# Scores pipeline of the second attention: tensor-engine issue order, earlier look-ahead of the next tile's head scores, and the release conditions of the xs and ex slots

A Trainium2 kernel in raw Bass, reviewed for correctness before it was run.

## The reference

~~~python
import numpy as np
import jax
import jax.numpy as jnp
def _softmax(x, axis=-1):
    return jax.nn.softmax(x, axis=axis)
def _gelu(x):
    return jax.nn.gelu(x, approximate=True)
def _silu(x):
    return jax.nn.silu(x)
def _sigmoid(x):
    return jax.nn.sigmoid(x)
def _layernorm(x, axis=-1, eps=1e-05):
    m = jnp.mean(x, axis=axis, keepdims=True)
    v = jnp.var(x, axis=axis, keepdims=True)
    return (x - m) / jnp.sqrt(v + eps)
def _scatter_add(tgt, idx, src, axis=0):
    return tgt.at[idx].add(src)
def _segment_sum(src, seg, n):
    return jax.ops.segment_sum(src, seg, n)
kernel_name = 'mk_seq_postln_d2_jaxref_r8_acc20f'
def setup_inputs(seed: int=0):
    np.random.seed(seed)
    _w = jnp.asarray
    def _L0_attn_setup():
        import math
        import jax, jax.numpy as jnp
        import numpy as np
        N_HEADS = 16
        THETA = 10000.0
        def _rope_cos_sin(S, head_dim):
            half = head_dim // 2
            inv_freq = 1.0 / THETA ** (jnp.arange(half, dtype=jnp.float32) / half)
            t = jnp.arange(S, dtype=jnp.float32)
            freqs = t[:, None] * inv_freq[None, :]
            return (jnp.cos(freqs), jnp.sin(freqs))
        def _apply_rope(x, cos, sin):
            half = x.shape[-1] // 2
            x1, x2 = (x[..., :half], x[..., half:])
            c = cos[None, None, :, :]
            s = sin[None, None, :, :]
            return jnp.concatenate([x1 * c - x2 * s, x1 * s + x2 * c], axis=-1)
        key = jax.random.key(seed)
        k1, k2, k3 = jax.random.split(key, 3)
        B, S, D = (4, 256, 128)
        x = jax.random.normal(k1, (B, S, D), dtype=jnp.float32)
        w_qkv = jax.random.normal(k2, (3 * D, D), dtype=jnp.float32) * (1.0 / math.sqrt(D))
        w_out = jax.random.normal(k3, (D, D), dtype=jnp.float32) * (1.0 / math.sqrt(D))
        return {'x': x, 'w_qkv': w_qkv, 'w_out': w_out}
    _L0_attn_in = _L0_attn_setup()
    def _L0_ffn_setup():
        import jax, jax.numpy as jnp
        import numpy as np
        D_IN, D_HID = (128, 512)
        def _ternary(key, shape):
            return jax.random.randint(key, shape, -1, 2).astype(jnp.float32)
        def _tlin(x, w, s):
            return jnp.einsum('bsi,oi->bso', x, w) * s
        key = jax.random.key(seed)
        ks = jax.random.split(key, 12)
        inv = lambda fan: 1.0 / np.sqrt(fan).astype(np.float32)
        return {'x': jax.random.normal(ks[0], (4, 256, D_IN), dtype=jnp.float32), 'w1_w': _ternary(ks[1], (D_HID, D_IN)), 'w1_s': jax.random.uniform(ks[2], (D_HID,), dtype=jnp.float32) * inv(D_IN), 'w2_w': _ternary(ks[3], (D_HID, D_IN)), 'w2_s': jax.random.uniform(ks[4], (D_HID,), dtype=jnp.float32) * inv(D_IN), 'h1_w': _ternary(ks[5], (D_HID, D_HID)), 'h1_s': jax.random.uniform(ks[6], (D_HID,), dtype=jnp.float32) * inv(D_HID), 'h2_w': _ternary(ks[7], (D_HID, D_HID)), 'h2_s': jax.random.uniform(ks[8], (D_HID,), dtype=jnp.float32) * inv(D_HID), 'w3_w': _ternary(ks[9], (D_IN, D_HID)), 'w3_s': jax.random.uniform(ks[10], (D_IN,), dtype=jnp.float32) * inv(D_HID)}
    _L0_ffn_in = _L0_ffn_setup()
    def _L1_attn_setup():
        import jax, jax.numpy as jnp
        import numpy as np
        B, N, DIM = (4, 128, 128)
        H, DH = (16, 64)
        NUM_MEM = 4
        TOPK = 64
        QK_SCALE = 10.0
        def l2norm(t, eps=1e-12):
            return t / jnp.clip(jnp.linalg.norm(t, axis=-1, keepdims=True), eps)
        key = jax.random.key(seed)
        ks = jax.random.split(key, 12)
        s = 0.02
        inp = {'x': jax.random.normal(ks[0], (B, N, DIM), dtype=jnp.float32), 'Wq': jax.random.normal(ks[1], (DIM, H * DH), dtype=jnp.float32) * s, 'Wk': jax.random.normal(ks[2], (DIM, H * DH), dtype=jnp.float32) * s, 'Wv': jax.random.normal(ks[3], (DIM, H * DH), dtype=jnp.float32) * s, 'W_pre_th': jax.random.normal(ks[4], (H, H), dtype=jnp.float32) * (1.0 / H) ** 0.5, 'W_post_th': jax.random.normal(ks[5], (H, H), dtype=jnp.float32) * (1.0 / H) ** 0.5, 'mem_k': jax.random.normal(ks[6], (H, NUM_MEM, DH), dtype=jnp.float32), 'mem_v': jax.random.normal(ks[7], (H, NUM_MEM, DH), dtype=jnp.float32), 'head_scale_params': jnp.ones((1, H, 1, 1), dtype=jnp.float32), 'Wg': jax.random.normal(ks[8], (DIM, H * DH), dtype=jnp.float32) * s, 'bg': jnp.ones((H * DH,), dtype=jnp.float32), 'Wo': jax.random.normal(ks[9], (H * DH, DIM), dtype=jnp.float32) * s}
        return inp
    _L1_attn_in = _L1_attn_setup()
    def _L1_ffn_setup():
        import jax, jax.numpy as jnp
        import numpy as np
        DIM = 128
        HID = 64
        N_EXPERTS = 16
        TOP_K = 4
        key = jax.random.key(seed)
        ks = jax.random.split(key, 8)
        s = 0.02
        x = jax.random.normal(ks[0], (2, 128, DIM), dtype=jnp.float32)
        gate_w = jax.random.normal(ks[1], (N_EXPERTS, DIM), dtype=jnp.float32) * s
        w1 = jax.random.normal(ks[2], (N_EXPERTS, HID, DIM), dtype=jnp.float32) * s
        w3 = jax.random.normal(ks[3], (N_EXPERTS, HID, DIM), dtype=jnp.float32) * s
        w2 = jax.random.normal(ks[4], (N_EXPERTS, DIM, HID), dtype=jnp.float32) * s
        sw1 = jax.random.normal(ks[5], (HID, DIM), dtype=jnp.float32) * s
        sw3 = jax.random.normal(ks[6], (HID, DIM), dtype=jnp.float32) * s
        sw2 = jax.random.normal(ks[7], (DIM, HID), dtype=jnp.float32) * s
        return {'x': x, 'gate_w': gate_w, 'w1': w1, 'w3': w3, 'w2': w2, 'sw1': sw1, 'sw3': sw3, 'sw2': sw2}
    _L1_ffn_in = _L1_ffn_setup()
    _d = {'L0_attn_x': _L0_attn_in['x'], 'L0_attn_w_qkv': _L0_attn_in['w_qkv'], 'L0_attn_w_out': _L0_attn_in['w_out'], 'L0_ffn_w1_w': _L0_ffn_in['w1_w'], 'L0_ffn_w1_s': _L0_ffn_in['w1_s'], 'L0_ffn_w2_w': _L0_ffn_in['w2_w'], 'L0_ffn_w2_s': _L0_ffn_in['w2_s'], 'L0_ffn_h1_w': _L0_ffn_in['h1_w'], 'L0_ffn_h1_s': _L0_ffn_in['h1_s'], 'L0_ffn_h2_w': _L0_ffn_in['h2_w'], 'L0_ffn_h2_s': _L0_ffn_in['h2_s'], 'L0_ffn_w3_w': _L0_ffn_in['w3_w'], 'L0_ffn_w3_s': _L0_ffn_in['w3_s'], 'L1_attn_Wq': _L1_attn_in['Wq'], 'L1_attn_Wk': _L1_attn_in['Wk'], 'L1_attn_Wv': _L1_attn_in['Wv'], 'L1_attn_W_pre_th': _L1_attn_in['W_pre_th'], 'L1_attn_W_post_th': _L1_attn_in['W_post_th'], 'L1_attn_mem_k': _L1_attn_in['mem_k'], 'L1_attn_mem_v': _L1_attn_in['mem_v'], 'L1_attn_head_scale_params': _L1_attn_in['head_scale_params'], 'L1_attn_Wg': _L1_attn_in['Wg'], 'L1_attn_bg': _L1_attn_in['bg'], 'L1_attn_Wo': _L1_attn_in['Wo'], 'L1_ffn_gate_w': _L1_ffn_in['gate_w'], 'L1_ffn_w1': _L1_ffn_in['w1'], 'L1_ffn_w3': _L1_ffn_in['w3'], 'L1_ffn_w2': _L1_ffn_in['w2'], 'L1_ffn_sw1': _L1_ffn_in['sw1'], 'L1_ffn_sw3': _L1_ffn_in['sw3'], 'L1_ffn_sw2': _L1_ffn_in['sw2']}
    _x0 = _d['L0_attn_x']
    _d['L0_attn_x'] = jax.random.normal(jax.random.fold_in(jax.random.key(seed), 1), (8, 512, 128), dtype=_x0.dtype)
    del _x0
    return _d
def reference(L0_attn_x, L0_attn_w_qkv, L0_attn_w_out, L0_ffn_w1_w, L0_ffn_w1_s, L0_ffn_w2_w, L0_ffn_w2_s, L0_ffn_h1_w, L0_ffn_h1_s, L0_ffn_h2_w, L0_ffn_h2_s, L0_ffn_w3_w, L0_ffn_w3_s, L1_attn_Wq, L1_attn_Wk, L1_attn_Wv, L1_attn_W_pre_th, L1_attn_W_post_th, L1_attn_mem_k, L1_attn_mem_v, L1_attn_head_scale_params, L1_attn_Wg, L1_attn_bg, L1_attn_Wo, L1_ffn_gate_w, L1_ffn_w1, L1_ffn_w3, L1_ffn_w2, L1_ffn_sw1, L1_ffn_sw3, L1_ffn_sw2):
    def _L0_attn_ref(x, w_qkv, w_out):
        import math
        import jax, jax.numpy as jnp
        import numpy as np
        N_HEADS = 16
        THETA = 10000.0
        def _rope_cos_sin(S, head_dim):
            half = head_dim // 2
            inv_freq = 1.0 / THETA ** (jnp.arange(half, dtype=jnp.float32) / half)
            t = jnp.arange(S, dtype=jnp.float32)
            freqs = t[:, None] * inv_freq[None, :]
            return (jnp.cos(freqs), jnp.sin(freqs))
        def _apply_rope(x, cos, sin):
            half = x.shape[-1] // 2
            x1, x2 = (x[..., :half], x[..., half:])
            c = cos[None, None, :, :]
            s = sin[None, None, :, :]
            return jnp.concatenate([x1 * c - x2 * s, x1 * s + x2 * c], axis=-1)
        B, S, D = x.shape
        H = N_HEADS
        hd = D // H
        qkv = x @ w_qkv.T
        q, k, v = jnp.split(qkv, 3, axis=-1)
        def reshape(t):
            return t.reshape(B, S, H, hd).transpose(0, 2, 1, 3)
        q, k, v = (reshape(q), reshape(k), reshape(v))
        cos, sin = _rope_cos_sin(S, hd)
        q = _apply_rope(q.astype(jnp.float32), cos, sin).astype(x.dtype)
        k = _apply_rope(k.astype(jnp.float32), cos, sin).astype(x.dtype)
        scale = math.sqrt(hd)
        scores = jnp.einsum('bhsd,bhtd->bhst', q, k) / scale
        causal = jnp.tril(jnp.ones((S, S), dtype=bool))
        scores = jnp.where(causal[None, None], scores, -jnp.inf)
        attn = jax.nn.softmax(scores.astype(jnp.float32), axis=-1).astype(x.dtype)
        out = jnp.einsum('bhst,bhtd->bhsd', attn, v)
        out = out.transpose(0, 2, 1, 3).reshape(B, S, D)
        return out @ w_out.T
    def _L0_ffn_ref(x, w1_w, w1_s, w2_w, w2_s, h1_w, h1_s, h2_w, h2_s, w3_w, w3_s):
        import jax, jax.numpy as jnp
        import numpy as np
        D_IN, D_HID = (128, 512)
        def _ternary(key, shape):
            return jax.random.randint(key, shape, -1, 2).astype(jnp.float32)
        def _tlin(x, w, s):
            return jnp.einsum('bsi,oi->bso', x, w) * s
        h = jax.nn.silu(_tlin(x, w1_w, w1_s)) * _tlin(x, w2_w, w2_s)
        h = jax.nn.gelu(_tlin(h, h1_w, h1_s), approximate=False)
        h = jax.nn.gelu(_tlin(h, h2_w, h2_s), approximate=False)
        return _tlin(h, w3_w, w3_s)
    def _L1_attn_ref(x, Wq, Wk, Wv, W_pre_th, W_post_th, mem_k, mem_v, head_scale_params, Wg, bg, Wo):
        import jax, jax.numpy as jnp
        import numpy as np
        B, N, DIM = (4, 128, 128)
        H, DH = (16, 64)
        NUM_MEM = 4
        TOPK = 64
        QK_SCALE = 10.0
        def l2norm(t, eps=1e-12):
            return t / jnp.clip(jnp.linalg.norm(t, axis=-1, keepdims=True), eps)
        b, n, _ = x.shape
        q = (x @ Wq).reshape(b, n, H, DH).transpose(0, 2, 1, 3)
        k = (x @ Wk).reshape(b, n, H, DH).transpose(0, 2, 1, 3)
        v = (x @ Wv).reshape(b, n, H, DH).transpose(0, 2, 1, 3)
        mk = jnp.broadcast_to(mem_k[None], (b, H, NUM_MEM, DH))
        mv = jnp.broadcast_to(mem_v[None], (b, H, NUM_MEM, DH))
        k = jnp.concatenate([mk, k], axis=2)
        v = jnp.concatenate([mv, v], axis=2)
        q = l2norm(q)
        k = l2norm(k)
        dots = jnp.einsum('bhid,bhjd->bhij', q, k) * QK_SCALE
        dots = jnp.einsum('hg,bgij->bhij', W_pre_th, dots)
        mask_value = -jnp.finfo(dots.dtype).max
        j = n + NUM_MEM
        col_pos = jnp.arange(j) - NUM_MEM
        causal = jnp.arange(n)[:, None] < col_pos[None, :]
        dots = jnp.where(causal[None, None], mask_value, dots)
        top = jax.lax.top_k(dots, TOPK)[0]
        vk = top[..., -1:]
        dots = jnp.where(dots < vk, mask_value, dots)
        attn = jax.nn.softmax(dots, axis=-1)
        attn = jnp.einsum('hg,bgij->bhij', W_post_th, attn)
        out = jnp.einsum('bhij,bhjd->bhid', attn, v)
        out = out * head_scale_params
        out = out.transpose(0, 2, 1, 3).reshape(b, n, H * DH)
        gates = x @ Wg + bg
        out = out * jax.nn.sigmoid(gates)
        return out @ Wo
    def _L1_ffn_ref(x, gate_w, w1, w3, w2, sw1, sw3, sw2):
        import jax, jax.numpy as jnp
        import numpy as np
        DIM = 128
        HID = 64
        N_EXPERTS = 16
        TOP_K = 4
        bsz, seq_len, dim = x.shape
        xf = x.reshape(-1, dim)
        T = xf.shape[0]
        probs = jax.nn.softmax(xf @ gate_w.T, axis=-1)
        top_w, top_idx = jax.lax.top_k(probs, TOP_K)
        top_w = top_w / jnp.sum(top_w, axis=-1, keepdims=True)
        rows = jnp.arange(T)[:, None]
        combine = jnp.zeros((T, N_EXPERTS), dtype=xf.dtype).at[rows, top_idx].set(top_w)
        h1 = jnp.einsum('td,ehd->teh', xf, w1)
        h3 = jnp.einsum('td,ehd->teh', xf, w3)
        act = jax.nn.silu(h1) * h3
        eout = jnp.einsum('teh,edh->ted', act, w2)
        moe_out = jnp.einsum('ted,te->td', eout, combine)
        shared = jax.nn.silu(xf @ sw1.T) * (xf @ sw3.T) @ sw2.T
        return (moe_out + shared).reshape(bsz, seq_len, dim)
    x = L0_attn_x
    x = _layernorm(x + _L0_attn_ref(x, L0_attn_w_qkv, L0_attn_w_out), axis=-1)
    x = _layernorm(x + _L0_ffn_ref(x, L0_ffn_w1_w, L0_ffn_w1_s, L0_ffn_w2_w, L0_ffn_w2_s, L0_ffn_h1_w, L0_ffn_h1_s, L0_ffn_h2_w, L0_ffn_h2_s, L0_ffn_w3_w, L0_ffn_w3_s), axis=-1)
    x = _layernorm(x + _L1_attn_ref(x, L1_attn_Wq, L1_attn_Wk, L1_attn_Wv, L1_attn_W_pre_th, L1_attn_W_post_th, L1_attn_mem_k, L1_attn_mem_v, L1_attn_head_scale_params, L1_attn_Wg, L1_attn_bg, L1_attn_Wo), axis=-1)
    x = _layernorm(x + _L1_ffn_ref(x, L1_ffn_gate_w, L1_ffn_w1, L1_ffn_w3, L1_ffn_w2, L1_ffn_sw1, L1_ffn_sw3, L1_ffn_sw2), axis=-1)
    return x
_drawn_inputs = setup_inputs
def setup_inputs(seed=0):
    import zlib
    import numpy as np
    out = dict(_drawn_inputs(seed))
    spreads = {'L1_attn_head_scale_params': (1.0, 0.6), 'L1_attn_bg': (1.0, 0.6)}
    factors = {'L0_ffn_w1_w': 8.0,
     'L0_ffn_w1_s': 8.0,
     'L0_ffn_w2_w': 8.0,
     'L0_ffn_w2_s': 8.0,
     'L0_ffn_h1_w': 8.0,
     'L0_ffn_h1_s': 8.0,
     'L0_ffn_h2_w': 8.0,
     'L0_ffn_h2_s': 8.0,
     'L0_ffn_w3_w': 8.0,
     'L0_ffn_w3_s': 8.0,
     'L1_attn_Wg': 8.0,
     'L1_ffn_gate_w': 8.0,
     'L1_ffn_w1': 8.0,
     'L1_ffn_w3': 8.0,
     'L1_ffn_w2': 8.0,
     'L1_ffn_sw1': 8.0,
     'L1_ffn_sw3': 8.0,
     'L1_ffn_sw2': 8.0}
    for name, (base, spread) in spreads.items():
        noise = np.random.default_rng([zlib.crc32(name.encode()), seed]).standard_normal(out[name].shape)
        drawn = base * np.exp(spread * noise) if base else spread * noise
        out[name] = jnp.asarray(drawn.astype(out[name].dtype))
    for name, factor in factors.items():
        out[name] = (out[name] * factor).astype(out[name].dtype)
    return out
~~~

## The kernel before

This version passed the check below.

Parts that the change does not touch are left out, as marked.

~~~python
from contextlib import ExitStack
from math import erf, exp, pi, sqrt
import numpy as np
import concourse.bass as bass
from concourse import mybir
F32 = mybir.dt.float32
BF16 = mybir.dt.bfloat16
ALU = mybir.AluOpType
ACT = mybir.ActivationFunctionType
X = mybir.AxisListType.X
P = 128
B, S, D = 8, 512, 128
TT = S // P
EPS = 1e-5
LOW = -1.0e30
LOWEST = -3.0e38
H0, HD0 = 16, 8
PAIRS = H0 // 2
SCALE0 = 1.0 / HD0 ** 0.5
SETS = 2
HS = H0 // SETS
SUM_COLS = 2 * HD0
V_COLS = 3 * SUM_COLS
Q_PARTS = (0, 0, 1, 1, 0, 2)
K_PARTS = (0, 1, 0, 1, 2, 0)
SLOTS = len(Q_PARTS)
MAX_ROW = SLOTS * HD0
STACK = MAX_ROW + 3
E_SLOTS = 3
HID0 = 512
KC = HID0 // P
H1, HD1, MEM, TOPK = 16, 64, 4, 64
NC = H1 * HD1 // P
J = MEM + S
QK_SCALE = 10.0
R8 = P // H1
SUBS = S // R8
PER_TILE = P // R8
GROUP = 4
RB = 64
PER_BLOCK = RB // R8
ROUNDS = TOPK // 8
TILE_ORDER = (3, 1, 0, 2)
SEQ = [PER_TILE * t + u for t in TILE_ORDER for u in range(PER_TILE)]
PAIR = 2
STEPS = SUBS // PAIR
STEPS_TILE, STEPS_BLOCK = PER_TILE // PAIR, PER_BLOCK // PAIR
SCORES_AT = {1: 0, 0: H1 * (MEM + P * 3), 2: 0, 3: 0}
SCORES_N = H1 * (MEM + P * 3) + H1 * (MEM + P)
MIX_SLOTS, X_SLOTS, E1_SLOTS, A_SLOTS = 4, 8, 4, 4
LIVE = 3
NARROW_FROM = 12
WINDOW = 16
AIM = TOPK - (WINDOW + 1) / 2
DAMP = (0.8, 0.6, 0.4)
COUNTS = len(DAMP)
EXPERTS, HID1, TOP_E = 16, 64, 4
MC = EXPERTS * HID1 // P
PAD_E = 8
def width(n):
    return MEM + GROUP * R8 * (n // GROUP + 1)
def narrow(n):
    return n >= NARROW_FROM
def ahead(s):
    out = [("qk", TILE_ORDER[0], g) for g in range(H1)] if s < 0 else []
    for o in range(TT):
        t, at = TILE_ORDER[o], STEPS_TILE * (o - 1)
        if s == STEPS_TILE * o + STEPS_TILE // 2 + 1:
            out.append(("g", t))
        per, begin = (3, at) if o > 1 else (8, at + STEPS_TILE - 2)
        if o and s >= begin:
            out += [("qk", t, g) for g in range(H1) if g // per == s - begin]
    return out
def pieces(w):
    return [(0, w)] if w <= 512 else [(0, w // 2), (w // 2, w - w // 2)]
class Ring:
    def __init__(self, keys):
        self.order = {k: n for n, k in enumerate(keys)}
        assert len(self.order) == len(keys)
    def bank(self, key):
        return self.order[key] % 2
    def nth(self, key):
        return self.order[key] + 1
def weight_layout():
    sizes = dict(wq=P, wqs=P, wk=P, wks=P, wv=P, wo0=SETS * P, w1s=KC, w2s=KC, h1s=KC, h2s=KC, w3s=P,
                 Wk=H1 * HD1, Wq=H1 * HD1, Wv=H1 * HD1, Wg=H1 * HD1, bg=NC, hs=P, Wo=NC * P, memk=NC * MEM,
                 pre=P, post=P, gate=EXPERTS)
    const = dict(rope_c=S, rope_s=S, ident=P, heads=P, sums=P, first=SUBS, slope=SUBS, rank=WINDOW)
    return sizes, const
def columns(sizes):
    at, out = 0, {}
    for k, n in sizes.items():
        out[k] = (at, at + n)
        at += n
    return out, at
def network(nc, xT_d, x_d, w_d, c_d, cb_d, memv_d, ffn1_d, ffn2_d, moe_d, parts_d, maxes_d, out_d):
    W_AT, W_N = columns(weight_layout()[0])
    C_AT, C_N = columns(weight_layout()[1])
    F1_AT, F1_N = columns(dict(w1=HID0, w2=HID0, h1=KC * HID0))
    F2_AT, F2_N = columns(dict(h2=KC * HID0, w3=KC * P))
    M_AT, M_N = columns(dict(w1=MC * P + HID1, w3=MC * P + HID1, w2=(MC + 1) * P, spread=MC * P))
    with ExitStack() as ctx:
        def sb(name, shape, dt=F32):
            return ctx.enter_context(nc.sbuf_tensor(name, shape, dt))
        def sem(name):
            s = ctx.enter_context(nc.semaphore(name))
            sems.append(s)
            return s
        sems = []
        wts = sb("wts", [P, W_N])
        cst = sb("cst", [P, C_N])
        CB_N = 3 * P + GROUP * GROUP * R8
        cstb = sb("cstb", [P, CB_N], BF16)
        memv = sb("memv", [MEM, H1 * HD1])
        powers = sb("powers", [P, TT + 2 * PAIR])
        def w(name):
            a, b = W_AT[name]
            return wts[:, a:b]
        def c(name):
            a, b = C_AT[name]
            return cst[:, a:b]
        ident = c("ident")
        identb, mask_s, mask_t = cstb[:, 0:P], cstb[:, P:2 * P], cstb[:, 2 * P:3 * P]
        mix_mask = cstb[:, 3 * P:].rearrange("p (v j) -> p v j", v=GROUP)
        tokens = sb("tokens", [P, 3 * S])
        xT = tokens[:, 0:S]
        x0, x1 = (tokens[:, S * z:S * z + S].rearrange("p (t d) -> p t d", t=TT) for z in (1, 2))
        res = sb("res", [P, TT, D])
        x2 = sb("x2", [P, TT, D])
        xe = sb("xe", [P, MEM + S])
        stats = sb("stats", [P, TT, 6])
        mv = sb("mv", [P, TT, 2])
        var = sb("var", [P, TT])
        rstd = sb("rstd", [P, TT])
        xT1 = xT
        x3, xT3, x4 = x0, xT, x1
        kT = sb("kT", [P, NC * J])
        qT = sb("qT", [P, NC * S])
        vx = sb("vx", [P, (TT + 1) * H1 * HD1])
        dots = sb("dots", [P, SCORES_N])
        at2 = sb("at2", [P, TT * H1 * RB])
        tail = sb("tail", [MEM, H1, RB // 2])
        gate = sb("gate", [P, NC, P])
        mixin = sb("mixin", [P, MIX_SLOTS, J])
        squares = sb("squares", [P, 4 * S])
        xs_own = sb("xs", [P, X_SLOTS - 2, J])
        xs = [xs_own[:, i] for i in range(X_SLOTS - 2)] + [tokens[:, J * i:J * i + J] for i in range(2)]
        ex_own = sb("ex", [P, E1_SLOTS - 2, J])
        ex = [ex_own[:, i] for i in range(E1_SLOTS - 2)] + [squares[:, J * i:J * i + J] for i in range(2)]
        left_own = sb("left", [P, J])
        left = [left_own[:, :], squares[:, 2 * J:3 * J]]
# ... lines 152 to 188 left out
        E_N = S + 3 * P + 2 * P + P
        E_OFF = [0, S, S + 3 * P, S + 5 * P]
# ... lines 191 to 225 left out
        banks_a = [ctx.enter_context(nc.psum_tensor(f"pa{i}", [P, 512], F32)) for i in range(2)]
        banks_o = [ctx.enter_context(nc.psum_tensor(f"po{i}", [P, 512], F32)) for i in range(2)]
        banks_m = [ctx.enter_context(nc.psum_tensor(f"pm{i}", [P, 512], F32)) for i in range(2)]
        banks_t = [ctx.enter_context(nc.psum_tensor(f"pt{i}", [P, 512], F32)) for i in range(2)]
        def scores_keys():
            a = []
            for s in range(-1, STEPS + 3):
                for what in ahead(s):
                    if what[0] == "g":
                        a += [what + (z,) for z in range(2)]
                    else:
                        a += [what + (z,) for z in range(len(pieces(MEM + P * (what[1] + 1))))]
                if s >= 3 and has_tail(s - 3):
                    a.append(("tail", s - 3))
            o = [x for r in range(S // RB) for x in [("av", r)] + ([("wo", r // 2)] if r % 2 else [])]
            m = [("mix", i, z) for i in range(SUBS) for z in range(len(pieces(width(SEQ[i]))))]
            return a, o, m, [("post", i) for i in range(SUBS)]
        def has_tail(s):
            return SEQ[PAIR * s] % PER_TILE >= PER_TILE - GROUP
        KEYS = scores_keys()
        FRONT_A = (["v"] + [("st", h, k) for h in range(H0) for k in range(TT)] + ["x1T"]
                   + [("f1", k) for k in range(KC)] + [("h1", k) for k in range(KC)] + [("h2", k) for k in range(KC)] + ["x2T"]
                   + [x for k in range(NC + 1) for x in ([("k", k)] if k < NC else []) + ([("kn", k - 1)] if k else [])]
                   + [("vx", k, z) for k in range(TT + 1) for z in range(2)] + [("q", k) for k in range(NC)] + ["qn"])
        S_FIRST = [(i, h) for i in range(TT) for h in range(HS)]
        S_SECOND = [(i, h) for i in range(TT) for h in range(HS, H0)]
        FRONT_O = (["rq", "rqs", "rk", "rks"] + [("s",) + k for k in S_FIRST] + [("mT", 0)] + [("s",) + k for k in S_SECOND] + [("mT", 1)]
                   + [("den", 0), ("den", 1), "y0"]
                   + [("f2", k) for k in range(KC)] + ["y1"])
        EXPERTS_A = ["x3T"] + [("m1", k) for k in range(MC + 1)]
        EXPERTS_O = ["lg", "cT"] + [x for k in range(MC + 1) for x in [("m3", k)] + ([("cb", k)] if k < MC else [])] + ["y3"]
        RINGS = [Ring(FRONT_A + KEYS[0]), Ring(FRONT_O + KEYS[1] + ["bad"]), Ring(KEYS[2]), Ring(KEYS[3])]
        RINGS_AGAIN = [Ring(k) for k in KEYS]
        RINGS_EXPERTS = [Ring(EXPERTS_A), Ring(EXPERTS_O)]
# ... lines 260 to 297 left out
        ex_done = sem("ex_done")
        summed = sem("summed")
        attn_done = sem("attn_done")
        og_done = sem("og_done")
        ex_e_done = sem("ex_e_done")
# ... lines 303 to 315 left out
        with nc.Block() as block:
# ... lines 317 to 337 left out
            @block.scalar
            def _(act):
                act.wait_ge(a_full, 1)
                nc.scalar.activation(nr[:, 0, 0:NC * MEM], banks_a[0][:, 0:NC * MEM], ACT.Sqrt).then_inc(a_free, 1)
            @block.vector
# ... lines 343 to 396 left out
        SEARCHED = [s for s in range(STEPS) if narrow(SEQ[PAIR * s])]
        def searched(s, full):
            return not full and s in SEARCHED
        def scores_sync(sp, R):
            A, O, M, T = R
# ... lines 402 to 410 left out
        def scores_gpsimd(pool, chain, R, full):
            nc.gpsimd.memset(attn[:, :, :], 0.0).then_inc(zero_done, 1)
            def scale(s):
                pool.wait_ge(summed, s + 1)
                p = s % LIVE
                if searched(s, full):
# ... lines 417 to 423 left out
                for z, m, n in pair_of(s):
                    nc.gpsimd.tensor_scalar(wsc[:, m % A_SLOTS], post_b[:, :], rsum[:, p, z:z + 1], 1.0, ALU.mult, ALU.mult).then_inc(attn_done, 1)
            def first_threshold(s):
                q, p, n = SEARCHED.index(s), s % LIVE, SEQ[PAIR * s]
# ... lines 428 to 446 left out
                    corrected(s - 1, 1)
                if s >= 2:
                    scale(s - 2)
        def scores_tensor(pe, R):
            A, O, M, T = R
            a_bank, o_bank = empty_banks(pe, A, O)
            def gates_and_heads(s):
                for what in ahead(s):
                    t = what[1]
                    if what[0] == "g":
                        rows = slice(MEM + P * t, MEM + P * t + P)
                        for z in range(2):
                            bank = a_bank(("g", t, z))
                            for k in range(NC // 2):
                                kk = NC // 2 * z + k
                                ins = nc.tensor.matmul(bank[:, P * k:P * k + P], w("Wg")[:, P * kk:P * kk + P], xe[:, rows],
                                                       start=True, stop=True)
                            ins.then_inc(a_full, 1)
                    else:
                        g = what[2]
                        at = HD1 * (g % 2)
                        for z, (j0, jn) in enumerate(pieces(MEM + P * (t + 1))):
                            nc.tensor.matmul(a_bank(("qk", t, g, z))[:, 0:jn], qT_v[at:at + HD1, g // 2, P * t:P * t + P],
                                             kT_v[at:at + HD1, g // 2, j0:j0 + jn], start=True, stop=True).then_inc(a_full, 1)
            def mix(m, n):
                pe.wait_ge(mix_in[m % MIX_SLOTS], 16 * (m // MIX_SLOTS + 1))
                for z, (j0, jn) in enumerate(pieces(width(n))):
                    last = z == last_piece(n)
                    if M.nth(("mix", m, z)) > 2:
                        pe.wait_ge(m_free, M.nth(("mix", m, z)) - 2)
                    bank = banks_m[M.bank(("mix", m, z))]
                    ins = nc.tensor.matmul(bank[:, 0:jn], pre_b[:, :], mixin[:, m % MIX_SLOTS, j0:j0 + jn], start=True, stop=not last)
                    if last:
                        ins = nc.tensor.matmul(bank[:, jn - GROUP * R8:jn], identb, mix_mask[:, n % GROUP], start=False, stop=True)
                    ins.then_inc(m_full, 1)
            def post(s):
                for z, m, n in pair_of(s):
                    pe.wait_ge(attn_done, m + 1)
                    if T.nth(("post", m)) > 2:
                        pe.wait_ge(t_free, T.nth(("post", m)) - 2)
                    bank = banks_t[T.bank(("post", m))]
                    for k in range(n // PER_TILE + 1):
                        ins = nc.tensor.matmul(bank[:, P * k:P * k + P], attn[:, m % A_SLOTS, P * k:P * k + P], wsc[:, m % A_SLOTS],
                                               start=True, stop=True)
                    ins.then_inc(t_full, 1)
                if has_tail(s):
                    bank = a_bank(("tail", s))
                    for z, m, n in pair_of(s):
                        j0 = P * (n // PER_TILE + 1)
                        ins = nc.tensor.matmul(bank[0:MEM, P * z:P * z + P], attn[:, m % A_SLOTS, j0:j0 + MEM], wsc[:, m % A_SLOTS],
                                               start=True, stop=True)
                    ins.then_inc(a_full, 1)
            def values(r):
                t, odd = divmod(SEQ[PER_BLOCK * r] // PER_BLOCK, 2)
                pe.wait_ge(t_free, T.nth(("post", PER_BLOCK * r + PER_BLOCK - 1)))
                if odd:
                    pe.wait_ge(a_free, A.nth(("tail", STEPS_BLOCK * (r + 1) - 1)))
                bank = o_bank(("av", r))
                for h in range(H1):
                    at, col = HD1 * (h % 2), RB * (h // 2)
                    for k in range(t + 1):
                        ins = nc.tensor.matmul(bank[at:at + HD1, col:col + RB], vx_v[:, k, HD1 * h:HD1 * h + HD1], at_v[:, k, h, :],
                                               start=k == 0, stop=k == t and not odd)
                    if odd:
                        ins = nc.tensor.matmul(bank[at:at + HD1, col + RB // 2:col + RB], vx_v[0:MEM, t + 1, HD1 * h:HD1 * h + HD1],
                                               tail[:, h, :], start=False, stop=True)
                ins.then_inc(o_full, 1)
            def project(o):
                pe.wait_ge(o_free, O.nth(("av", 2 * o + 1)))
                bank = o_bank(("wo", o))
                for k in range(NC):
                    ins = nc.tensor.matmul(bank[:, 0:P], og[:, k, :], w("Wo")[:, P * k:P * k + P], start=k == 0, stop=k == NC - 1)
                ins.then_inc(o_full, 1)
            gates_and_heads(-1)
            for s in range(-1, STEPS + STEPS_BLOCK + 2):
                if s >= 0:
                    gates_and_heads(s)
                if s + 1 < STEPS:
                    for z, m, n in pair_of(s + 1):
                        mix(m, n)
                if s >= STEPS_BLOCK + 3 and (s - 3) % STEPS_BLOCK == 0:
                    values((s - 3) // STEPS_BLOCK - 1)
                if 3 <= s < STEPS + 3:
                    post(s - 3)
                if s > STEPS_TILE and (s - 5) % STEPS_TILE == 0:
                    project((s - 5) // STEPS_TILE - 1)
        def scores_scalar(act, R, full):
            A, O, M, T = R
            def gates(t):
                o = TILE_ORDER.index(t)
                if o:
                    act.wait_ge(o_free, O.nth(("av", 2 * o - 1)))
                for z in range(2):
                    act.wait_ge(a_full, A.nth(("g", t, z)))
                    bank = banks_a[A.bank(("g", t, z))]
                    for k in range(NC // 2):
                        kk = NC // 2 * z + k
                        ins = nc.scalar.activation(gate[:, kk], bank[:, P * k:P * k + P], ACT.Tanh, scale=0.5, bias=w("bg")[:, kk:kk + 1])
                    ins.then_inc(a_free, 1)
            def head(t, g):
                o = TILE_ORDER.index(t)
                wt = MEM + P * (t + 1)
                if g == 0 and o:
                    for s in mix_in:
                        act.wait_ge(s, 16 * max(o - 1, 1) * PER_TILE // MIX_SLOTS)
                for z, (j0, jn) in enumerate(pieces(wt)):
                    key = ("qk", t, g, z)
                    act.wait_ge(a_full, A.nth(key))
                    at = SCORES_AT[t] + g * wt + j0
                    nc.scalar.activation(dots[:, at:at + jn], banks_a[A.bank(key)][:, 0:jn], ACT.Copy,
                                         scale=rq[:, t, g:g + 1]).then_inc(a_free, 1)
            def gates_and_heads(s):
                for what in ahead(s):
                    if what[0] == "g":
                        gates(what[1])
                    else:
                        head(what[1], what[2])
            def mixed(s):
                if PAIR * s >= X_SLOTS:
                    act.wait_ge(attn_done, PAIR * s + PAIR - X_SLOTS)
                for y, m, n in pair_of(s):
                    for z, (j0, jn) in enumerate(pieces(width(n))):
                        act.wait_ge(m_full, M.nth(("mix", m, z)))
                        nc.scalar.copy(xs[m % X_SLOTS][:, j0:j0 + jn], banks_m[M.bank(("mix", m, z))][:, 0:jn]).then_inc(m_free, 1)
            def count(s, r):
                q = SEARCHED.index(s)
                act.wait_ge(thr_done[r - 1] if r else thr_ready, q + 1)
                if r == 0 and PAIR * s >= E1_SLOTS:
                    act.wait_ge(attn_done, PAIR * s + PAIR - E1_SLOTS)
                for z, m, n in pair_of(s):
                    ins = nc.scalar.activation(ex[m % E1_SLOTS][:, 0:width(n)], xs[m % X_SLOTS][:, 0:width(n)], ACT.Sign, scale=-1.0,
                                               bias=thr[:, s % LIVE, z:z + 1], accum_out=signs[:, s % LIVE, z:z + 1])
                ins.then_inc(counted[r], 1)
            def exponentials(s):
                act.wait_ge(negm_done, s + 1)
                if searched(s, full):
                    act.wait_ge(thr_done[-1], SEARCHED.index(s) + 1)
                elif PAIR * s >= E1_SLOTS:
                    act.wait_ge(attn_done, PAIR * s + PAIR - E1_SLOTS)
                for z, m, n in pair_of(s):
                    nc.scalar.activation(ex[m % E1_SLOTS][:, 0:width(n)], xs[m % X_SLOTS][:, 0:width(n)], ACT.Exp,
                                         bias=negm[:, s % LIVE, z:z + 1]).then_inc(ex_done, 1)
            def posted(s):
                r = s // STEPS_BLOCK
                if s % STEPS_BLOCK == 0 and r:
                    act.wait_ge(o_full, O.nth(("av", r - 1)))
                for z, m, n in pair_of(s):
                    t, u = n // PER_TILE, n % PER_BLOCK
                    act.wait_ge(t_full, T.nth(("post", m)))
                    bank = banks_t[T.bank(("post", m))]
                    nc.scalar.copy(at_v[:, 0:t + 1, :, R8 * u:R8 * u + R8],
                                   bank[:, 0:P * (t + 1)].rearrange("p (k h i) -> p k h i", k=t + 1, h=H1)).then_inc(t_free, 1)
                if has_tail(s):
                    act.wait_ge(a_full, A.nth(("tail", s)))
                    bank = banks_a[A.bank(("tail", s))]
                    v = R8 * (SEQ[PAIR * s] % GROUP)
                    nc.scalar.copy(tail[:, :, v:v + PAIR * R8].rearrange("p h (z i) -> p z h i", z=PAIR),
                                   bank[0:MEM, 0:PAIR * P].rearrange("p (z h i) -> p z h i", z=PAIR, h=H1)).then_inc(a_free, 1)
            gates_and_heads(-1)
            for s in range(STEPS + 4):
                if s < STEPS:
                    mixed(s)
                if 2 <= s < STEPS + 2 and searched(s - 2, full):
                    count(s - 2, 2)
                if 1 <= s <= STEPS and searched(s - 1, full):
                    count(s - 1, 0)
                if s >= 4:
                    posted(s - 4)
                if 2 <= s < STEPS + 2:
                    exponentials(s - 2)
                gates_and_heads(s)
                if 1 <= s <= STEPS and searched(s - 1, full):
                    count(s - 1, 1)
        def scores_vector(dve, chain, R, full):
            A, O, M, T = R
            def maxima(s):
                p, search = s % LIVE, searched(s, full)
                for z, m, n in pair_of(s):
                    dve.wait_ge(m_free, M.nth(("mix", m, last_piece(n))))
                    found = chain.mark(nc.vector.max(out=top[:, p, z], in_=xs[m % X_SLOTS][:, 0:width(n)]))
                    if search:
                        seen = chain.mark(nc.vector.bn_stats(moments[:, p, z], xs[m % X_SLOTS][:, 0:width(n) - GROUP * R8:2]))
                chain.after(found)
                nc.vector.tensor_scalar(negm[:, p], top[:, p, :, 0], -1.0, None, ALU.mult).then_inc(negm_done, 1)
                if search:
                    chain.after(seen)
                    for z in range(PAIR):
                        ins = nc.vector.bn_aggr(meanvar[:, p, z], moments[:, p, z])
                    ins.then_inc(moments_done, 1)
            def in_turn(s):
                wn = width(SEQ[PAIR * s])
                src = [xs[m % X_SLOTS][:, 0:wn] for z, m, n in pair_of(s)]
                t8 = [top[:, s % LIVE, z] for z in range(PAIR)]
                done = [None] * PAIR
                for _ in range(ROUNDS - 1):
                    for z in range(PAIR):
                        if done[z]:
                            chain.after(done[z])
                        done[z] = chain.mark(nc.vector.match_replace(out=left[z][:, 0:wn], in_to_replace=t8[z], in_values=src[z], imm_value=LOWEST))
                        src[z], t8[z] = left[z][:, 0:wn], best[:, z, 0:8]
                    for z in range(PAIR):
                        chain.after(done[z])
                        done[z] = chain.mark(nc.vector.max(out=t8[z], in_=src[z]))
                chain.after(done[-1])
                return [best[:, z, 7:8] for z in range(PAIR)]
            def near_threshold(s):
                wn = width(SEQ[PAIR * s])
                dve.wait_ge(thr_done[-1], SEARCHED.index(s) + 1)
                done = [None] * PAIR
                for z, m, n in pair_of(s):
                    done[z] = chain.mark(nc.vector.tensor_scalar(left[z][:, 0:wn], xs[m % X_SLOTS][:, 0:wn], thr[:, s % LIVE, z:z + 1], None,
                                                                 ALU.is_gt, ALU.add, accum_out=above[:, n:n + 1]))
                for z, m, n in pair_of(s):
                    chain.after(done[z])
                    done[z] = chain.mark(nc.vector.scalar_tensor_tensor(out=left[z][:, 0:wn], in0=left[z][:, 0:wn], scalar=LOWEST,
                                                                        in1=xs[m % X_SLOTS][:, 0:wn], op0=ALU.mult, op1=ALU.add))
                for k in range(WINDOW // 8):
                    for z in range(PAIR):
# ... lines 665 to 677 left out
            def select(s):
                if searched(s, full):
                    bounds = near_threshold(s)
                else:
                    bounds = in_turn(s) if width(SEQ[PAIR * s]) >= TOPK else [LOWEST] * PAIR
                for z, m, n in pair_of(s):
                    wn = width(n)
# ... lines 685 to 691 left out
                    if m >= PER_TILE and wn < full_width:
                        nc.vector.memset(attn[:, m % A_SLOTS, wn:full_width], 0.0)
                    ins = nc.vector.scalar_tensor_tensor(out=attn[:, m % A_SLOTS, 0:wn], in0=xs[m % X_SLOTS][:, 0:wn], scalar=bounds[z],
                                                         in1=ex[m % E1_SLOTS][:, 0:wn], op0=ALU.is_ge, op1=ALU.mult,
                                                         accum_out=ssum[:, s % LIVE, z:z + 1])
                ins.then_inc(summed, 1)
            def gated_rows(r):
                o, odd = divmod(r, 2)
# ... lines 700 to 709 left out
            for s in range(STEPS + STEPS_BLOCK + 3):
# ... lines 711 to 714 left out
                if s >= STEPS_BLOCK + 4 and (s - 4) % STEPS_BLOCK == 0:
                    gated_rows((s - 4) // STEPS_BLOCK - 1)
                if s > STEPS_TILE and (s - 6) % STEPS_TILE == 0:
                    residual((s - 6) // STEPS_TILE - 1)
        def front(b, block):
            A, O, M, T = RINGS
            @block.sync
            def _(sp):
# ... lines 723 to 726 left out
                for z, (stack, slots) in enumerate(((q_stack, Q_PARTS), (k_stack, K_PARTS))):
# ... lines 728 to 730 left out
                    for slot, part in enumerate(slots):
                        heads = parts_d[z][:, part * S:(part + 1) * S].rearrange("(a h d) s -> h d a s", h=2, d=HD0)
                        for hp in range(2):
                            at = RB * hp + HD0 * slot
                            sp.dma_start(stack[at:at + HD0], heads[hp]).then_inc(stack_in, 16)
                for g in range(SETS):
                    sp.wait_ge(rows_done, g + 1)
# ... lines 738 to 740 left out
                    for hp in range(2):
                        at = RB * hp + MAX_ROW
                        sp.dma_start(q_stack[at:at + 3, HS // 2 * g:HS // 2 * (g + 1)], rows[hp]).then_inc(rows_in, 16)
                scores_sync(sp, RINGS)
            @block.gpsimd
# ... lines 746 to 776 left out
            def _(pe):
# ... lines 778 to 786 left out
                def rows_scores(i, h):
                    bank = o_bank(("s", i, h))
                    at = RB * (h % 2)
                    nc.tensor.matmul(bank[:, 0:P * (i + 1)], q_stack[at:at + MAX_ROW, h // 2, P * i:P * i + P],
                                     k_stack[at:at + MAX_ROW, h // 2, 0:P * (i + 1)], start=True, stop=False)
                    nc.tensor.matmul(bank[:, P * i:P * i + P], identb, mask_s, start=False, stop=True).then_inc(o_full, 1)
                def maxima(g):
# ... lines 794 to 798 left out
                def columns_scores(h):
                    at = RB * (h % 2)
                    for k in range(TT):
                        bank = a_bank(("st", h, k))
                        nc.tensor.matmul(bank[:, 0:S - P * k], k_stack[at:at + STACK, h // 2, P * k:P * k + P],
                                         q_stack[at:at + STACK, h // 2, P * k:S], start=True, stop=False)
                        nc.tensor.matmul(bank[:, 0:P], identb, mask_t, start=False, stop=True).then_inc(a_full, 1)
                def values0(h):
                    pe.wait_ge(a_free, A.nth(("st", h, TT - 1)))
                    a, odd = divmod(h, 2)
                    at = 2 * SUM_COLS * (a % (HS // 2))
                    for k in range(TT):
                        ins = nc.tensor.matmul(banks_t[h // HS][at:at + 2 * SUM_COLS, P * k:S],
                                               v_pad[:, k, a, SUM_COLS * odd:SUM_COLS * odd + 2 * SUM_COLS],
                                               exps[:, h % E_SLOTS, E_OFF[k]:E_OFF[k] + S - P * k],
# ... lines 814 to 898 left out
                for k in range(NC):
                    pe.wait_ge(q_sq, k + 1)
                    for t in range(TT):
                        ins = nc.tensor.matmul(bank[:, H1 * t + 2 * k:H1 * t + 2 * k + 2], sq[:, k % 2, P * t:P * t + P],
                                               c("heads")[:, 0:P:HD1], start=True, stop=True)
                    ins.then_inc(q_summed if k < NC - 1 else a_full, 1)
                pe.wait_ge(k_done, NC)
                pe.wait_ge(rq_done, 1)
# ... lines 907 to 909 left out
            @block.scalar
            def _(act):
                def filled(key):
                    act.wait_ge(a_full, A.nth(key))
                    return banks_a[A.bank(key)]
                def copied(key, dst, src=slice(0, 512)):
# ... lines 916 to 921 left out
                for h in range(H0):
                    if h >= E_SLOTS:
                        act.wait_ge(av0_done, h - E_SLOTS + 1)
                    for k in range(TT):
                        bank = filled(("st", h, k))
# ... lines 927 to 936 left out
                for k in range(NC + 1):
                    if k < NC:
                        copied(("k", k), kT_v[:, k, MEM:J])
                    if k:
                        bank = filled(("kn", k - 1))
                        if k >= 3:
                            act.wait_ge(k_done, k - 2)
                        nc.scalar.activation(nr[:, (k - 1) % 2], bank[:, :], ACT.Sqrt).then_inc(a_free, 1)
                for k in range(TT + 1):
# ... lines 946 to 951 left out
                nc.scalar.activation(rq[:, :, :].rearrange("p t h -> p (t h)"), filled("qn")[:, 0:TT * H1], ACT.Sqrt).then_inc(a_free, 1)
                act.wait_ge(rq_done, 1)
                scores_scalar(act, RINGS, False)
            @block.vector
            def _(dve):
# ... lines 957 to 1027 left out
        def again(block):
# ... lines 1029 to 1037 left out
            @block.scalar
            def _(act):
                scores_scalar(act, RINGS_AGAIN, True)
            @block.vector
            def _(dve):
                scores_vector(dve, Chain(dve, v_chain), RINGS_AGAIN, True)
        def experts(b, block):
            A, O = RINGS_EXPERTS
# ... lines 1046 to 1056 left out
            def _(pe):
# ... lines 1058 to 1072 left out
                for k in range(MC + 1):
                    n = P if k < MC else HID1
                    nc.tensor.matmul(a_bank(("m1", k))[0:n, :], mw("w1")[:, P * k:P * k + n], xT3[:, :], start=True,
                                     stop=True).then_inc(a_full, 1)
# ... lines 1077 to 1083 left out
                for t in range(TT):
                    for k in range(MC + 1):
                        n = P if k < MC else HID1
                        ins = nc.tensor.matmul(bank[:, P * t:P * t + P], acts[0:n, k, P * t:P * t + P], mw("w2")[0:n, P * k:P * k + P],
                                               start=k == 0, stop=k == MC)
                ins.then_inc(o_full, 1)
            @block.scalar
            def _(act):
                def filled(key):
                    act.wait_ge(a_full, A.nth(key))
                    return banks_a[A.bank(key)]
                nc.scalar.copy(xT3[:, :], filled("x3T")[:, :]).then_inc(a_free, 1)
                act.wait_ge(o_free, O.nth("lg"))
                nc.scalar.activation(gates_e[:, :, 0:EXPERTS], logits[:, :, :], ACT.Exp).then_inc(ex_e_done, 1)
                for k in range(MC + 1):
                    n = P if k < MC else HID1
                    bank = filled(("m1", k))
                    if k >= 2:
                        act.wait_ge(o_free, O.nth(("m3", k - 2)))
                    nc.scalar.activation(silu1[0:n, k % 2], bank[0:n, :], ACT.Silu).then_inc(a_free, 1)
            @block.vector
            def _(dve):
# ... lines 1106 to 1130 left out
                for k in range(MC + 1):
                    n = P if k < MC else HID1
                    bank = filled(("m3", k))
                    dve.wait_ge(a_free, A.nth(("m1", k)))
                    dst = gated[:, k % 2] if k < MC else acts[0:n, k]
                    nc.vector.tensor_tensor(dst, bank[0:n, :], silu1[0:n, k % 2], ALU.mult).then_inc(o_free, 1)
                    if k < MC:
# ... lines 1138 to 1177 left out
def thresholds():
    first, slope = np.zeros((P, SUBS), np.float32), np.zeros((P, SUBS), np.float32)
    def quantile(share):
        lo, hi = -10.0, 10.0
        for _ in range(60):
            mid = (lo + hi) / 2
            lo, hi = (mid, hi) if (1 + erf(mid / sqrt(2))) / 2 < share else (lo, mid)
        return lo
    for n in range(NARROW_FROM, SUBS):
# ... lines 1187 to 1191 left out
def laid_out(a):
# ... lines 1193 to 1204 left out
    pre = np.tile(a["L1_attn_W_pre_th"].T, (R8, R8))
    post = np.tile(np.repeat(a["L1_attn_W_post_th"].T, R8, axis=1), (R8, 1))
# ... lines 1207 to 1223 left out
def kernel(**inputs):
# ... lines 1225 to 1229 left out
    d = {k: nc.dram_tensor(f"{k}_dram", v.shape, mybir.dt.from_np(v.dtype), kind="ExternalInput").ap() for k, v in arrays.items()}
    parts = nc.dram_tensor("parts_dram", [2, P, 3 * S], BF16, kind="Internal").ap()
    maxes = nc.dram_tensor("maxes_dram", [SETS, HS, 3 * S], BF16, kind="Internal").ap()
    out = nc.dram_tensor("out_dram", [B, S, D], F32, kind="ExternalOutput").ap()
# ... lines 1234 to 1237 left out
~~~

## The change

The change aims to shorten stalls in the pipelined score loop. Tensor now issues the head-mixing matmuls of the next step before the gates and look-ahead head scores, so the mixing results that ScalarE needs next are ready sooner. The head scores of the second tile start one step earlier. ScalarE now takes back `xs` and `ex` slots as soon as VectorE's `summed` says the selection has read them, without waiting for GpSimd's later `attn_done`.

~~~diff
--- before.py
+++ after.py
@@ -66,9 +66,9 @@
     for o in range(TT):
         t, at = TILE_ORDER[o], STEPS_TILE * (o - 1)
         if s == STEPS_TILE * o + STEPS_TILE // 2 + 1:
             out.append(("g", t))
-        per, begin = (3, at) if o > 1 else (8, at + STEPS_TILE - 2)
+        per, begin = (3, at) if o > 1 else (8, at + STEPS_TILE - 3)
         if o and s >= begin:
             out += [("qk", t, g) for g in range(H1) if g // per == s - begin]
     return out
 def pieces(w):
@@ -518,13 +518,13 @@
                     ins = nc.tensor.matmul(bank[:, 0:P], og[:, k, :], w("Wo")[:, P * k:P * k + P], start=k == 0, stop=k == NC - 1)
                 ins.then_inc(o_full, 1)
             gates_and_heads(-1)
             for s in range(-1, STEPS + STEPS_BLOCK + 2):
-                if s >= 0:
-                    gates_and_heads(s)
                 if s + 1 < STEPS:
                     for z, m, n in pair_of(s + 1):
                         mix(m, n)
+                if s >= 0:
+                    gates_and_heads(s)
                 if s >= STEPS_BLOCK + 3 and (s - 3) % STEPS_BLOCK == 0:
                     values((s - 3) // STEPS_BLOCK - 1)
                 if 3 <= s < STEPS + 3:
                     post(s - 3)
@@ -562,18 +562,18 @@
                     else:
                         head(what[1], what[2])
             def mixed(s):
                 if PAIR * s >= X_SLOTS:
-                    act.wait_ge(attn_done, PAIR * s + PAIR - X_SLOTS)
+                    act.wait_ge(summed, s + 1 - X_SLOTS // PAIR)
                 for y, m, n in pair_of(s):
                     for z, (j0, jn) in enumerate(pieces(width(n))):
                         act.wait_ge(m_full, M.nth(("mix", m, z)))
                         nc.scalar.copy(xs[m % X_SLOTS][:, j0:j0 + jn], banks_m[M.bank(("mix", m, z))][:, 0:jn]).then_inc(m_free, 1)
             def count(s, r):
                 q = SEARCHED.index(s)
                 act.wait_ge(thr_done[r - 1] if r else thr_ready, q + 1)
                 if r == 0 and PAIR * s >= E1_SLOTS:
-                    act.wait_ge(attn_done, PAIR * s + PAIR - E1_SLOTS)
+                    act.wait_ge(summed, s + 1 - E1_SLOTS // PAIR)
                 for z, m, n in pair_of(s):
                     ins = nc.scalar.activation(ex[m % E1_SLOTS][:, 0:width(n)], xs[m % X_SLOTS][:, 0:width(n)], ACT.Sign, scale=-1.0,
                                                bias=thr[:, s % LIVE, z:z + 1], accum_out=signs[:, s % LIVE, z:z + 1])
                 ins.then_inc(counted[r], 1)
@@ -581,9 +581,9 @@
                 act.wait_ge(negm_done, s + 1)
                 if searched(s, full):
                     act.wait_ge(thr_done[-1], SEARCHED.index(s) + 1)
                 elif PAIR * s >= E1_SLOTS:
-                    act.wait_ge(attn_done, PAIR * s + PAIR - E1_SLOTS)
+                    act.wait_ge(summed, s + 1 - E1_SLOTS // PAIR)
                 for z, m, n in pair_of(s):
                     nc.scalar.activation(ex[m % E1_SLOTS][:, 0:width(n)], xs[m % X_SLOTS][:, 0:width(n)], ACT.Exp,
                                          bias=negm[:, s % LIVE, z:z + 1]).then_inc(ex_done, 1)
             def posted(s):
~~~

## The check

The check is the build for the chip, then a run in the instruction-level simulator with its race detector on. The run must end, and the outputs must be finite and agree with the reference within bounds. The ways it can end:

A. it passes
B. a data race: two accesses to the same memory (SBUF, PSUM or DRAM) that nothing orders, a PSUM bank conflict among them
C. a semaphore race: a wait that different increments can meet, or an increment or clear that is not ordered with a wait and can change what the wait sees
D. deadlock or hang: instructions wait on each other for ever, whether the build finds the cycle, the simulator stops, or the run times out
E. NaN or inf turns up in an output or on the way
F. wrong values: finite, but they differ from the reference by more than the check allows
G. a read of memory that was never written or still holds another tile's data, or an access out of bounds
H. the build refuses the kernel: no space, an operand or instruction that the hardware rules do not allow, or a check of the builder such as low-precision accumulation
I. the chip stops the program with an error

## The review, before the run

**Slot release, `xs` and `ex`.** `mixed(s)` now waits `summed >= s + 1 - 4`. `summed` rises once per step, on the last `scalar_tensor_tensor` of the pair, so the wait means that steps 0..s-4 are selected. Step s reuses the `xs` slots of step s-4. The last VectorE reader shown is that instruction.

`count(s, 0)` and `exponentials(s)` wait `summed >= s - 1`, so steps 0..s-2 are done, and `ex` has four slots (two steps). GpSimd's `scale` itself waits on `summed`, and its visible lines touch `wsc` and `rsum`, not `xs` or `ex`. The counts match the old `attn_done` counts step for step. Safe as far as the code is shown.

**Earlier look-ahead.** For o = 1, `begin` goes from 6 to 5, so tile 1's heads fall at s = 5 and 6. They overwrite `dots` columns 0..4160, which tile 3 used. `head` at g = 0 waits for every `mix_in` at 64, meaning the loads of m = 0..15 have landed. With four `mixin` slots, load 15 needs mix 11. Tensor issues mix 11 at s = 4, and ScalarE has consumed it in `mixed(5)` before `gates_and_heads(5)`. This wait can be met. `scores_keys` builds ring A from the same `ahead`, so bank order and counts follow the move.

**Tensor order against `m_free`.** This is the place that deserves the least trust. Tensor at trip s now runs `mix` for step s+1 and then `gates_and_heads(s)`. ScalarE at trip s runs `mixed(s)`, later `gates_and_heads(s)`, and only in trip s+1 `mixed(s+1)`. Each mix piece waits `m_free >= M.nth(...) - 2`, because ring M has two banks.

With one piece per sub-block, step s+1 has two keys and both need only `mixed(s)`. That is fine. `pieces(w)` splits when w > 512, and `width(n)` is 4 + 32·(n//4 + 1). For n = 48..59 it is at most 484. For n = 60..63 it is 516, hence two pieces. `SEQ` begins with tile 3, so m = 12..15 (steps 6 and 7) have two pieces each.

The keys number as follows:
- m = 0..11 are nth 1..12.
- (12,0) and (12,1) are 13 and 14.
- (13,0) and (13,1) are 15 and 16.

Tensor, trip s = 5:
- (12,0) waits `m_free >= 11` and (12,1) waits `>= 12`. Both are met by `mixed(5)`.
- (13,0) waits `m_free >= 13`. The only increment shown on `m_free` is ScalarE's copy in `mixed`, and the 13th is the first copy of `mixed(6)`.

ScalarE, trip s = 5:
- `mixed(5)` brings `m_free` to 12.
- `gates_and_heads(5)` follows. `ahead(5)` contains `("g", 3)`, since 5 = 8·0 + 4 + 1.
- `gates(3)` waits `act.wait_ge(a_full, A.nth(("g", t, z)))`. Tensor raises that count in its own `gates_and_heads(5)`, which now stands after the blocked mix of m = 13.

So Tensor waits for `mixed(6)`, which sits behind ScalarE's `gates(3)`, which waits for Tensor. No other engine can break the cycle. In the earlier order the gates came before mix 13, so it did not arise. The gate key was already at s = 5, so the reorder alone closes the cycle, and the new `begin` only adds more heads behind it. Trip 6 has the same shape with step 7 and heads 8..15.

Later tiles have width at most 388 and one piece, so they would not block. The loop first meets this in the first batch's `front`, before any output is written.

**Other checks.** Trips 0..4 have an empty `ahead`, so the reorder changes nothing there. Shapes, dtypes and PSUM flags are untouched. No new read of unwritten data appears. Numerics are unchanged.

Chances: A 3%, B 2%, C 1%, D 92%, E 0.3%, F 0.5%, G 0.5%, H 0.5%, I 0.2%.

Forecast: D

## The result

The version deadlocked.

~~~text
DeadlockException: Deadlock detected!
simulate(): machine quiescent with 67 timeline(s) still parked — deadlock:
  core 0 I-2206: parked on DeviceAcquire { device: Engine { engine: PE, component: WAIT_STAGE }, role: OTHER, parts: DeviceParts { mask: 65535, mode: 0 } }
  core 0 I-2206: parked on SemWait { wait: SyncWait { sync_type: semaphore, id: 109, ant_name: Some("m_free"), wait_mode: sem_ge_imm, wait_value: Some(13), wait_reg: None }, receive_overhead_ns: 29 }
  core 0 I-2208: parked on DeviceAcquire { device: Engine { engine: PE, component: WAIT_STAGE }, role: OTHER, parts: DeviceParts { mask: 65535, mode: 0 } }
  core 0 I-2209: parked on DeviceAcquire { device: Engine { engine: PE, component: WAIT_STAGE }, role: OTHER, parts: DeviceParts { mask: 65535, mode: 0 } }
  core 0 I-2211: parked on DeviceAcquire { device: Engine { engine: PE, component: WAIT_STAGE }, role: OTHER, parts: DeviceParts { mask: 65535, mode: 0 } }
  core 0 I-2212: parked on DeviceAcquire { device: Engine { engine: PE, component: WAIT_STAGE }, role: OTHER, parts: DeviceParts { mask: 65535, mode: 0 } }
  core 0 I-2213: parked on DeviceAcquire { device: Engine { engine: PE, component: WAIT_STAGE }, role: OTHER, parts: DeviceParts { mask: 65535, mode: 0 } }
  core 0 I-2214: parked on DeviceAcquire { device: Engine { engine: PE, component: WAIT_STAGE }, role: OTHER, parts: DeviceParts { mask: 65535, mode: 0 } }
  core 0 I-2216: parked on DeviceAcquire { device: Engine { engine: PE, component: WAIT_STAGE }, role: OTHER, parts: DeviceParts { mask: 65535, mode: 0 } }
  core 0 I-2218: parked on DeviceAcquire { device: Engine { engine: PE, component: ISSUE_QUEUE }, role: OTHER, parts: DeviceParts { mask: 65535, mode: 0 } }
  core 0 I-2218: parked on DeviceAcquire { device: Engine { engine: PE, component: SEQ }, role: OTHER, parts: DeviceParts { mask: 65535, mode: 0 } }
  core 0 I-274: parked on SemWait { wait: SyncWait { sync_type: semaphore, id: 105, ant_name: Some("a_free"), wait_mode: sem_ge_imm, wait_value: Some(164), wait_reg: None }, receive_overhead_ns: 0 }
  core 0 I-3693: parked on SemWait { wait: SyncWait { sync_type: semaphore, id: 104, ant_name: Some("a_full"), wait_mode: sem_ge_imm, wait_value: Some(147), wait_reg: None }, receive_overhead_ns: 8 }
  core 0 I-3694: parked on DeviceAcquire { device: Engine { engine: Activation, component: WAIT_STAGE }, role: OTHER, parts: DeviceParts { mask: 65535, mode: 0 } }
  core 0 I-3695: parked on DeviceAcquire { device: Engine { engine: Activation, component: WAIT_STAGE }, role: OTHER, parts: DeviceParts { mask: 65535, mode: 0 } }
[cut]
~~~

## The repair

A later version passed the same check. Against the failing version:

~~~diff
--- before.py
+++ after.py
@@ -513,22 +513,25 @@
                 ins.then_inc(o_full, 1)
             def project(o):
                 pe.wait_ge(o_free, O.nth(("av", 2 * o + 1)))
                 bank = o_bank(("wo", o))
                 for k in range(NC):
                     ins = nc.tensor.matmul(bank[:, 0:P], og[:, k, :], w("Wo")[:, P * k:P * k + P], start=k == 0, stop=k == NC - 1)
                 ins.then_inc(o_full, 1)
             gates_and_heads(-1)
             for s in range(-1, STEPS + STEPS_BLOCK + 2):
+                first = s + 1 < STEPS and last_piece(SEQ[PAIR * (s + 1)]) == 0
+                if s >= 0 and not first:
+                    gates_and_heads(s)
                 if s + 1 < STEPS:
                     for z, m, n in pair_of(s + 1):
                         mix(m, n)
-                if s >= 0:
+                if s >= 0 and first:
                     gates_and_heads(s)
                 if s >= STEPS_BLOCK + 3 and (s - 3) % STEPS_BLOCK == 0:
                     values((s - 3) // STEPS_BLOCK - 1)
                 if 3 <= s < STEPS + 3:
                     post(s - 3)
                 if s > STEPS_TILE and (s - 5) % STEPS_TILE == 0:
                     project((s - 5) // STEPS_TILE - 1)
         def scores_scalar(act, R, full):
             A, O, M, T = R
~~~

## Which parts matter

Each of these was run through the same check:

- only the part of the repair at lines 522 to 522 (from `if s + 1 < STEPS:`) of the failing version: failed with a data race ("PsumBankConflict: PSUM bank conflict (core 0): Activation READ(pa0) and the earlier PE WRITE(pa0) both use PSUM bank 0, partitions 0-31, and nothing orders them: the earlier instruction is PE instruction #598 and engine Activation is only synchronized with PE instructions through #597. Two engines may not access one 2048-byte PSUM bank within the same 32-partition quadrant at the same time, reads included and whether or not their bytes overlap (here partitions 0-127 on PE and 0-127 on Activation): the bank is one single-ported RAM per partition and the h")

## Why

**The lines.** In `scores_tensor` the change put `mix(m, n)` of step s+1 ahead of `gates_and_heads(s)`. A mix piece obeys `pe.wait_ge(m_free, M.nth(("mix", m, z)) - 2)`, since ring M has two banks. `m_free` is raised by the copies in ScalarE's `mixed`.

**The counts.** `SEQ` starts with tile 3, so m = 0..15 are n = 48..63. Widths are 420, 452 and 484 for n = 48..59, one piece each, so m = 0..11 take keys 1 to 12. For n = 60..63 the width is 516 and `pieces` gives two. Hence (12,0), (12,1), (13,0) are keys 13, 14, 15, and (13,0) waits for `m_free` 13. That is the value on which I-2206 is parked.

Ring A of `front` holds 114 keys in `FRONT_A`, then 32 for tile 3's heads (16 heads, two pieces). `ahead(0)` to `ahead(4)` are empty and `ahead(5)` starts with `("g", 3)`, so key 147 is `("g", 3, 0)`. I-3693 is parked on `a_full` 147, and instructions parked in Activation's WAIT_STAGE follow it.

**Code order.**
- Tensor, trip 5: mix of m = 12, mix of m = 13, then `gates_and_heads(5)`, which raises `a_full` to 147.
- ScalarE: `mixed(5)` and then `gates_and_heads(5)` in trip 5. `mixed(6)`, whose first copy is the 13th `m_free`, comes in trip 6.

So Tensor stands at mix 13 waiting for ScalarE's `mixed(6)`. ScalarE stands earlier, in `gates(3)`, waiting for matmuls that Tensor issues only after mix 13. A step with two keys needs only `mixed(s)`. A step with four keys needs the first copies of its own `mixed(s + 1)`, one trip later.

The third shown wait, `a_free` 164, is a consequence. Key 148 is `("g", 3, 1)`, and tile 1's sixteen one-piece heads are 149 to 164, so it waits for the last of them. The engine of I-274 is not named.

**The repair.** `first` is true when step s+1 exists and has one piece per sub-block. Otherwise `if s >= 0 and not first:` issues gates and heads before the mixes, as in the version that passed. In trip 5 `a_full` then reaches 147 without mix 13, ScalarE goes on to `mixed(6)`, and the cycle is gone. This is a cure, since it removes the circular order itself. `last_piece` is left out above; its use in `mix` fits an index that is 1 for n = 60..63.

The second guard, `if s >= 0 and first:`, is needed too. The part at line 522 alone left `if s >= 0:` in place, so gates and heads were issued twice wherever `first` is false. Among those trips `ahead` is non-empty only in 5 and 6. The second issue rewrites ring A's banks and adds increments that no count includes. The run ended in a PSUM bank conflict on `pa0` between a PE write and an Activation read. The two guards must go in together.

**No part in it.** The `summed` waits in `mixed`, `count` and `exponentials`, and the new `begin`, stand unchanged in the version that passed. `begin` even serves the reorder. With the old value, heads 8..15 of tile 1 fall in trip 7, behind the mix of step 8, which begins tile 1. If the load for that mix waits for all sixteen heads, as the wait for 164 suggests, that too would lock (not run).

**Not settled.** The loading code in `scores_sync` is left out. The race run does not show that the rest of that variant would finish. Going back to the old Tensor order with the `summed` waits kept is not run.

## On a chip

Yes, it would hang there too: the circular semaphore waits are in the program itself, and the Trainium skill, "Debugging Trainium Hangs", gives an unsatisfiable set of semaphore waits as a cause of kernel hangs. The page "TensorE: Matmul & The Clock Gate" says that TensorE pulls only LDWEIGHTS ahead and keeps matmuls in program order, so the later gate matmuls could not overtake the parked mix. No run on a chip is shown.

## The review in hindsight

The review was right, and the tool stopped at the waits it had worked out. The deciding step was to number ring M key by key instead of assuming one piece per sub-block: "(13,0) waits `m_free >= 13`", set beside ScalarE's order of `mixed(5)`, `gates(3)`, `mixed(6)`. It also separated the causes correctly: "the reorder alone closes the cycle".

One gap is real, though harmless to the forecast. In weighing the reorder, it treated the new `begin` only as adding "more heads behind it". Asking why `begin` moved would have suggested that it supports the reorder. Tensor now mixes step 8 in trip 7 before `gates_and_heads(7)`, where the old `begin` of 6 would have placed heads 8..15 of the very tile that step 8 mixes. A repair that took `begin` back and kept the new order would, on the evidence of the wait for 164, risk a second cycle (not run).

## What to carry to other kernels

When work is moved earlier in an engine's in-order stream, compute the wait value of each moved instruction and ask which trip of the other engine supplies it, then check that nothing on the way there waits for work that now stands behind the move. Do the count for the irregular trips: here only steps with two pieces per sub-block outran a ring of two banks. When a repair moves a call under a condition, guard both places; the half-applied form issued the matmuls twice and ended in a PSUM bank conflict.
